# A change to a kernel

A Trainium2 kernel in raw Bass. Each change is traced through the code before it is run; then its result is given, and at the end why.

## The inputs

From the reference program:

~~~python
kernel_name = 'mk_xattn_seq_d2_seqx_r2_b4c051'
~~~

The reference program's inputs, by name, type and shape:

~~~text
x: float32 [4, 1024, 512]
ctx_1024: float32 [4, 64, 512]
L0_xattn_Wq_s: float32 [16, 512, 32]
L0_xattn_bq_s: float32 [16, 32]
L0_xattn_Wk_s: float32 [16, 512, 32]
L0_xattn_bk_s: float32 [16, 32]
L0_xattn_Wv_s: float32 [16, 512, 32]
L0_xattn_bv_s: float32 [16, 32]
L0_xattn_W1: float32 [512, 512]
L0_xattn_b1: float32 [512]
L0_xattn_g1: float32 [512]
L0_xattn_be1: float32 [512]
L0_xattn_Wq_c: float32 [16, 512, 32]
L0_xattn_bq_c: float32 [16, 32]
L0_xattn_Wk_c: float32 [16, 512, 32]
L0_xattn_bk_c: float32 [16, 32]
L0_xattn_Wv_c: float32 [16, 512, 32]
L0_xattn_bv_c: float32 [16, 32]
L0_xattn_W2: float32 [512, 512]
L0_xattn_b2: float32 [512]
L0_xattn_g2: float32 [512]
L0_xattn_be2: float32 [512]
L0_xattn_g3: float32 [512]
L0_xattn_be3: float32 [512]
L0_xattn_Wf1: float32 [512, 2048]
L0_xattn_bf1: float32 [2048]
L0_xattn_Wf2: float32 [2048, 512]
L0_xattn_bf2: float32 [512]
L1_xattn_Wt: float32 [512, 512]
L1_xattn_bt: float32 [512]
L1_xattn_Wv: float32 [512, 512]
L1_xattn_bv: float32 [512]
L1_xattn_Wg: float32 [512, 1024]
L1_xattn_bg: float32 [512]
L1_xattn_gamma: float32 [512]
L1_xattn_beta: float32 [512]
~~~

## The kernel

This version passes the check below. Parts that the changes do not touch are left out, as marked.

~~~python
import numpy as np
import concourse.bass as bass
from concourse import mybir
from contextlib import ExitStack
F32 = mybir.dt.float32
F32R = mybir.dt.float32r
BF16 = mybir.dt.bfloat16
ALU = mybir.AluOpType
ACT = mybir.ActivationFunctionType
AX = mybir.AxisListType.X
NB, T, C, H, DH = 4, 1024, 512, 16, 32
S = 64
KT = 4
EPS = 1e-5
SCALE = 1.0 / (DH ** -0.5)
NEG = -1e30
COLS = (("g1", 4), ("be1", 4), ("g2", 4), ("be2", 4), ("g3", 4), ("be3", 4), ("bq_s", 4), ("bk_s", 4), ("bv_s", 4),
        ("bq_c", 4), ("bk_c", 4), ("bf1", 16), ("bt", 4), ("bv1", 4))
class Signal:
    def __init__(self, sem, base=0):
        self.sem, self.base = sem, base
    def again(self, n):
        return Signal(self.sem, self.base + n)
class Waits:
    def __init__(self, e):
        self.e, self.passed = e, {}
    def wait_ge(self, signal, n):
        n += signal.base
        if self.passed.get(id(signal.sem), 0) < n:
            self.passed[id(signal.sem)] = n
            self.e.wait_ge(signal.sem, n)
class Space:
    pass
def three(e, dst, lhs, rhs, start, stop):
    (lh, ll), (rh, rl) = lhs, rhs
    e.matmul(dst, lh, rh, start=start, stop=False)
    e.matmul(dst, lh, rl, start=False, stop=False)
    return e.matmul(dst, ll, rh, start=False, stop=stop)
MAXU = []
# ... lines 40 to 47 left out
def spread(start, end, steps):
    steps = list(steps)
    total, done, out = sum(c for _, c in steps), 0.0, []
    for s, c in steps:
        out.append((start + (end - start) * done / total, s))
        done += c
    return out
def ln_times(b, qt, ld, lnT):
    d = lnT - ld
    out = [(ld, ("ld", b, qt))] + [(ld + (0.36 + 0.06 * i) * d, ("st", b, qt, i)) for i in range(2)]
    out += [(ld + 0.5 * d, ("va", b, qt)), (ld + 0.56 * d, ("rs", b, qt))]
    out += [(ld + (0.68 + 0.08 * i) * d, ("nm", b, qt, i)) for i in range(2)]
    for kp in range(2):
        at = lnT + 0.05 * kp
        out += [(at, ("lnT", b, qt, kp)), (at + 0.01, ("lnh", b, qt, kp)), (at + 0.03, ("lnl", b, qt, kp))]
    return out
def proj_times(g, c2, wq, start, end):
    out = [(start + (end - start) * k / 4, ("pj", g, c2, wq, k)) for k in range(KT)]
    return out + [(end, ("pjh", g, c2, wq)), (end + 0.02, ("pjl", g, c2, wq))]
def max_steps(g, c2):
    for r, (ti, h0, per, c0, w, diag) in enumerate(MAXU):
        if ti // 4 == c2:
            yield ("mx", g, r), per * w + 100
    if c2:
        yield ("mxm", g), 300
def attn_steps(g, c2):
    nj = 4 * c2 + 4
    for j in range(nj + 1):
        for i in range(4):
            if j < nj:
                yield ("sc", g, c2, j, i), 512 - max(0, 128 * (j - 4 * c2)) + 60
            else:
                yield ("none",), 240
            if i == (3 if j > 4 * c2 else 2) and j:
                yield ("pv", g, c2, j - 1), 800 * (512 - max(0, 128 * (j - 1 - 4 * c2))) / 512
    yield ("none",), 200
# ... lines 84 to 167 left out
    bank, before, last, free = {}, {}, {}, [-9.0] * 7
# ... lines 169 to 174 left out
def order2():
    T, X0 = 0.207, 16.68
    E = X0 + 28 * T
# ... lines 178 to 188 left out
    for c in range(8):
        X = X0 + 4 * T * c
# ... lines 191 to 206 left out
    for n in range(32):
        X = at2(n)
# ... lines 209 to 211 left out
        for hf in range(2):
# ... lines 213 to 228 left out
def order3():
    t = [(n - 2.2 + a, (s, n)) for n in range(4, 16) for a, s in ((-0.01, "wd"), (0, "w"))] + [(15, ("w4",)), (1.81, ("wv",))]
    for c in range(8):
        B = 17 * c
# ... lines 233 to 270 left out
def program(nc, A, out):
    top = ExitStack()
    with top:
        sems = {}
        def sem(name):
            if name not in sems:
                sems[name] = Signal(top.enter_context(nc.semaphore(name)))
            return sems[name]
        def sb(ctx, name, shape, dt=F32):
            return ctx.enter_context(nc.sbuf_tensor(name, shape, dt))
        psum = top.enter_context(nc.psum_tensor("psum", [128, 8, 512], F32))
        bank = [psum[:, i, :] for i in range(8)]
        dram = lambda name, shape: nc.dram_tensor(name, shape, F32, kind="Internal").ap()
        sa_d = dram("sa_d", [C, NB * T])
        x2_d = dram("x2_d", [NB * T, C])
        x3_d = dram("x3_d", [NB * T, C])
        wh_d, wl_d = dram("wh_d", [C, C]), dram("wl_d", [C, C])
        vp_d, wvp_d, u_d = dram("vp_d", [NB, C]), dram("wvp_d", [NB, C]), dram("u_d", [NB, C])
        rs_d = dram("rs_d", [32, 4, 512])
        gb_d, cb_d, t1_d = dram("gb_d", [1, C]), dram("cb_d", [NB, 1]), dram("t1_d", [NB * T, C])
        x_d = A["x"].rearrange("b t c -> (b t) c")
        out_d = out.rearrange("b t c -> (b t) c")
# ... lines 293 to 296 left out
        small = sb(top, "small", [128, 2, 128])
        ag = sb(top, "ag", [128, NB, 8])
        rw = sb(top, "rw", [128, NB, 8])
        sm4 = sb(top, "sm4", [128, NB, 8])
        cb = sb(top, "cb", [128, NB])
        half = sb(top, "half", [128, 8])
        col_at, n = {}, 0
        for name, width in COLS:
            col_at[name] = n
            n += width
        def col(name, k, rows=slice(0, 128)):
            return cols[rows, col_at[name] + k:col_at[name] + k + 1]
        s_half, s_const, d_cols = sem("s_half"), sem("s_const"), sem("d_cols")
        def norm_dve(e, x, o, sm, i):
            return e.tensor_scalar(o, x, sm[:, 64 + 2 * i:65 + 2 * i], sm[:, 104 + i:105 + i], ALU.subtract, ALU.mult)
        Q, Z, R = Space(), Space(), Space()
        Q.mx = sb(top, "mx", [128, 2, 64])
        Z.pl = sb(top, "pl", [128, KT, NB])
        Z.vcol = sb(top, "vcol", [128, KT, NB])
        Z.ocb = sb(top, "ocb", [NB, 1])
        with ExitStack() as ctx:
            Q.W = {nm: (sb(ctx, f"w{nm}h", [128, KT, C], F32R), sb(ctx, f"w{nm}l", [128, KT, C], F32R)) for nm in "qkv"}
# ... lines 319 to 325 left out
            with ExitStack() as early:
                Z.wt = sb(early, "wt", [128, KT, C])
                Z.wg = sb(early, "wg", [128, 8, C])
                Z.wv = sb(early, "wv1", [128, KT, C])
                Z.ct = sb(early, "ct4", [128, KT, NB, S])
                Z.wh = sb(early, "wh", [128, 2, C], F32R)
                Z.wl = sb(early, "wl", [128, 2, C], F32R)
                Z.orow = [sb(early, f"orow{i}", [NB, C]) for i in range(4)]
            Q.qs.append(sb(ctx, "qs1", [128, 4, T], F32R))
            Q.ks.append(sb(ctx, "ks1", [128, 4, T], F32R))
# ... lines 336 to 343 left out
        BO = 7
        O1 = order1()
        Q.bank, Q.before, Q.last = banks1(O1)
        O1 = [s for _, s in O1]
        Q.useA, Q.useP, Q.useM, Q.useS, Q.outS, Q.slot, Q.pv = {}, {}, {}, {}, {}, {}, {}
# ... lines 349 to 379 left out
        s_fillM, s_red, s_mxm, s_tq = sem("s_fillM"), sem("s_red"), sem("s_mxm"), sem("s_tq")
        s_fillS, s_freeS, s_pv, s_add = sem("s_fillS"), sem("s_freeS"), sem("s_pv"), sem("s_add")
        s_sao, s_rcp, s_rec, s_low = sem("s_sao"), sem("s_rcp"), sem("s_rec"), sem("s_low")
        def stk(par, w, c2):
            return d_stk[par, w, c2]
        def read(g, c2, wq):
            return Q.useS["sc", g, *((0, 3), (1, 3), (1, 7))[c2 + (c2 or wq)], 3] + 1
        def bank1(*use):
            return bank[Q.bank[use]]
        def released(w, use):
            if use[0] == "z":
# ... lines 391 to 410 left out
        def free1(w, *use):
            if Q.before[use]:
                released(w, Q.before[use])
        def over1(w, b):
            released(w, Q.last[b])
        def xn_ready(w, b, qt, k):
            w.wait_ge(s_xl1, 8 * b + 2 * qt + k // 2 + 1)
        def early_done(w):
            w.wait_ge(s_mm0, 13)
            w.wait_ge(d_out0, 16 * 5)
            for j in range(2):
                w.wait_ge(d_zm[j], 64)
        def x_rows(b, qt, i):
            return Q.xr[:, i, :] if b else Q.v[:, 2 * qt + i, :]
        def raw1(j):
            return Q.er[:, 4 * (j % 2):4 * (j % 2) + 4, :]
        def sp1(e, w):
            e.dma_start(cols[:], A["cols"]).then_inc(d_cols.sem, 16)
            for s in O1:
# ... lines 430 to 436 left out
                elif s == ("zld", 1):
                    e.dma_start(Z.ct[:], A["ctxT"].rearrange("(k p) (b s) -> p k b s", p=128, s=S)).then_inc(d_ct0.sem, 16)
                    e.dma_start(Z.wv[:], A["Wv1"].rearrange("(k p) n -> p k n", p=128)).then_inc(d_wv0.sem, 16)
                    e.dma_start(Z.orow[0][:], A["bv1r"].partition_broadcast(NB)).then_inc(d_rows.sem, 16)
                    e.dma_start(Z.orow[3][0:1, :], A["bg"].partition_broadcast(1)).then_inc(d_rows.sem, 16)
                    e.dma_start(Z.wg[:, 4:8, :], A["Wg"][C:2 * C, :].rearrange("(k p) n -> p k n", p=128)).then_inc(d_wg1.sem, 16)
# ... lines 443 to 445 left out
                elif s == ("zo", 12):
                    for u, (dst, src) in enumerate(((wvp_d, Z.orow[1]), (u_d, Z.orow[2]), (cb_d, Z.ocb))):
                        w.wait_ge(s_act0, u + 5)
                        e.dma_start(dst, src[:]).then_inc(d_out0.sem, 16)
# ... lines 450 to 478 left out
                elif s[0] == "stack":
                    _, g, c2, wq = s
                    par, ts = g % 2, slice(512 * c2, 512 * c2 + 512)
                    if g >= 2:
                        w.wait_ge(s_fillS, read(g - 2, c2, wq))
                    elif g:
                        early_done(w)
                    w.wait_ge(s_lo, 4 * g + 2 * c2 + wq + 1)
                    for r, part in enumerate(((0, 1, 0), (0, 0, 1))[wq]):
                        e.dma_start((Q.qs, Q.ks)[wq][par][32 * r:32 * r + 32, :, ts].bitcast(F32),
                                    Q.stage[2 * wq + part][:, ts].bitcast(F32)).then_inc(stk(par, wq, c2).sem, 16)
# ... lines 490 to 570 left out
        def pe1(e, w):
            w.wait_ge(s_const, 2)
            native = {}
            for m in range(4):
                native[m] = 128, C, lambda k, m=m: Z.wt[:, k, 128 * m:128 * m + 128], lambda k: Z.wg[:, k, :]
                native[4 + m] = 128, NB, lambda k, m=m: Z.wv[:, k, 128 * m:128 * m + 128], lambda k: Z.pl[:, k, :]
            native[8] = NB, C, lambda k: Z.pl[:, k, :], lambda k: Z.wv[:, k, :]
            native[9] = NB, C, lambda k: Z.vcol[:, k, :], lambda k: Z.wt[:, k, :]
            native[10] = NB, C, lambda k: Z.vcol[:, k, :], lambda k: Z.wg[:, 4 + k, :]
            native[11] = NB, 1, lambda k: Z.vcol[:, k, :], lambda k: bt[:, k:k + 1]
            native[12] = 1, C, lambda k: bt[:, k:k + 1], lambda k: Z.wg[:, k, :]
            for s in O1:
# ... lines 583 to 586 left out
                elif s[0] == "z":
                    u = s[1]
                    m, n, lhs, rhs = native[u]
                    if u < 4:
                        w.wait_ge(d_wt0, 16)
# ... lines 592 to 604 left out
                    for k in range(KT):
                        t = e.matmul(bank1("z", u)[0:m, 0:n], lhs(k), rhs(k), start=k == 0, stop=k == 3)
                    t.then_inc(s_mm0.sem, 1)
                elif s[0] == "wb":
# ... lines 609 to 626 left out
                elif s[0] == "pj":
# ... lines 628 to 632 left out
                    xn_ready(w, b, 2 * c2 + 1, k)
                    cs, ts = slice(128 * gg, 128 * gg + 128), slice(512 * c2, 512 * c2 + 512)
                    Wh, Wl = Q.W["qk"[wq]]
                    t = three(e, bank1(*s[:4]), (Wh[:, k, cs], Wl[:, k, cs]), (Q.xh[:, k, ts], Q.xl[:, k, ts]), k == 0, k == 3)
                    if k == 3:
                        t.then_inc(s_fillJ.sem, 1)
                elif s[0] == "mx":
# ... lines 640 to 645 left out
                    for v in range(per):
                        i = h0 + v
                        t = e.matmul(bank1(*s)[:, v * wd:v * wd + wd], Q.qs[par][0:96, i, 128 * ti:128 * ti + 128],
                                     Q.ks[par][0:96, i, c0:c0 + wd], start=True, stop=True)
                    t.then_inc(s_fillM.sem, 1)
                elif s[0] == "mxT":
# ... lines 652 to 657 left out
                    for ti in range(4 * c2, 4 * c2 + 4):
                        t = e.matmul(bank1(*s)[96:100, 128 * (ti % 4):128 * (ti % 4) + 128],
                                     Q.mx[:, g % 2, 32 * c2 + 4 * ti:32 * c2 + 4 * ti + 4], ident[:], start=True, stop=True)
                    t.then_inc(s_fillM.sem, 1)
                elif s[0] == "vm":
# ... lines 663 to 666 left out
                    xn_ready(w, b, st // 2, k)
                    ss = slice(128 * st, 128 * st + 128)
                    Wh, Wl = Q.W["v"]
                    t = three(e, bank1(*s[:3]), (Q.xh[:, k, ss], Q.xl[:, k, ss]), (Wh[:, k, :], Wl[:, k, :]), k == 0, k == 3)
                    if k == 3:
                        t.then_inc(s_fillA.sem, 1)
                elif s[0] == "sc":
# ... lines 674 to 685 left out
                    t = e.matmul(ps[:, off:512], Q.ks[par][0:100, i, 128 * j:128 * j + 128],
                                 Q.qs[par][0:100, i, 512 * c2 + off:512 * c2 + 512], start=True, stop=True)
                    t.then_inc(s_fillS.sem, 1)
                elif s[0] == "pv":
                    _, g, c2, j = s
                    gg, nj, off = g % 4, 4 * c2 + 4, max(0, 128 * (j - 4 * c2))
                    for i in range(4):
# ... lines 693 to 696 left out
                        h = 128 * gg + 32 * i
                        e.matmul(bank[BO][32 * i:32 * i + 32, off:512], Q.v[:, j, h:h + 32], src[:, off:512],
                                 start=j == 0, stop=j == nj - 1).then_inc(s_pv.sem, 1)
                elif s[0] == "fin":
# ... lines 701 to 704 left out
                    for i in range(4):
                        w.wait_ge(s_add, Q.slot[g, c2, 4 * c2 + 3, i] + 1)
                        t = e.matmul(bank1(*s)[32 * i:32 * i + 32, :], ones, Q.esum[c2][i][:], start=True, stop=True)
                    t.then_inc(s_fillS.sem, 1)
        def act1(e, w):
            w.wait_ge(d_cols, 16)
            for s in O1:
# ... lines 712 to 715 left out
                elif s[0] == "ze" and 9 <= s[1] <= 11:
                    u = s[1]
                    w.wait_ge(s_mm0, u + 1)
                    dst, n = ((Z.orow[1], C), (Z.orow[2], C), (Z.ocb, 1))[u - 9]
                    e.activation(dst[:], bank1("z", u)[0:NB, 0:n], ACT.Copy).then_inc(s_act0.sem, 1)
                elif s[0] == "ze" and s[1] < 4:
                    u = m = s[1]
# ... lines 723 to 795 left out
                elif s[0] == "sao":
# ... lines 797 to 800 left out
                    early_done(w)
                    e.activation(Q.sao[c2][:], bank[BO], ACT.Copy).then_inc(s_sao.sem, 1)
                elif s[0] == "fin":
                    u = Q.useS[s]
                    w.wait_ge(s_fillS, u + 1)
                    e.activation(Q.esum[s[1] % 2][0][:], bank1(*s), ACT.Copy).then_inc(s_freeS.sem, 1)
        def dve1(e, w):
# ... lines 808 to 810 left out
            for s in O1:
# ... lines 812 to 824 left out
                elif s[0] == "ze" and 4 <= s[1] < 8:
                    m = s[1] - 4
                    w.wait_ge(s_mm0, m + 5)
                    e.tensor_scalar(Z.vcol[:, m, :], bank1("z", m + 4)[:, 0:NB], col("bv1", m), None, ALU.add).then_inc(s_dve0.sem, 1)
                elif s in (("ze", 8), ("ze", 12)):
                    u = s[1]
                    n, row = (NB, Z.orow[0][:]) if u == 8 else (1, Z.orow[3][0:1, :])
                    w.wait_ge(d_rows, 32)
                    w.wait_ge(s_mm0, u + 1)
# ... lines 834 to 878 left out
                elif s[0] == "pjl":
                    _, g, c2, wq = s
                    ts = slice(512 * c2, 512 * c2 + 512)
                    w.wait_ge(s_hi, 4 * g + 2 * c2 + wq + 1)
                    w.wait_ge(s_oh, 8)
# ... lines 884 to 889 left out
                    w.wait_ge(s_fillM, u + 1)
                    if g >= 2:
                        w.wait_ge(s_fillM, Q.useM["mxT", g - 2, 1] + 1)
                    w.wait_ge(s_const, 5)
                    at = 4 * ti + h0 if diag else 32 + 4 * (ti - 4) + h0
                    if diag:
                        for v in range(per):
                            ps = bank1(*s)[:, v * wd:v * wd + wd]
                            t = e.tensor_tensor_reduce(out=ps, in0=ps, in1=mask_ts[:, 512 - wd:512], scale=1.0, scalar=-3e38,
                                                       op0=ALU.add, op1=ALU.max, accum_out=mx[:, at + v:at + v + 1])
                        t.then_inc(s_red.sem, 1)
                    else:
                        e.tensor_reduce(mx[:, at:at + 1], bank1(*s)[:, 0:wd], AX, ALU.max).then_inc(s_red.sem, 1)
                elif s[0] == "low":
                    _, g, c2, j, i = s
                    off = 128 * (j - 4 * c2)
                    ps = bank1("sc", g, c2, j, i)[:, off:off + 128]
                    w.wait_ge(s_fillS, Q.useS["sc", g, c2, j, i] + 1)
                    w.wait_ge(s_const, 6)
                    e.tensor_tensor(ps, ps, mask_st[:], ALU.add).then_inc(s_low.sem, 1)
                elif s[0] == "mxm":
                    g = s[1]
                    mx = Q.mx[:, g % 2, :]
                    w.wait_ge(s_red, len(MAXU) * g + len(MAXU))
                    e.tensor_reduce(mx[:, 48:64], mx[:, 16:48].rearrange("p (a n) -> p n a", a=2), AX, ALU.max).then_inc(s_mxm.sem, 1)
                elif s[0] == "f1":
                    f = s[1]
                    w.wait_ge(d_cmp, 16 * (f + 1))
                    e.reciprocal(cmp[f % 2], cmp[f % 2]).then_inc(s_rcp.sem, 1)
        with ExitStack() as ctx:
            R.W = {nm: (sb(ctx, f"{nm}h", [128, KT, C], F32R), sb(ctx, f"{nm}l", [128, KT, C], F32R))
                   for nm in ("W1", "Wq_c", "W2")}
            R.qh, R.ql = [sb(ctx, "qh0", [128, 4, 512], F32R)], [sb(ctx, "ql0", [128, 4, 512], F32R)]
            with ExitStack() as early:
                R.raw = [sb(early, f"raw2{j}", [128, KT, C]) for j in range(2)]
                R.wkv = sb(early, "wkv", [128, KT, C])
                R.ct = sb(early, "ctc", [128, KT, 256])
                bvc = sb(early, "bvc", [128, C])
            R.ah, R.al = sb(ctx, "ah", [128, KT, 512], F32R), sb(ctx, "al", [128, KT, 512], F32R)
            R.sx = sb(ctx, "sx", [128, 4, C])
            R.xt = [sb(ctx, "xt0", [128, 4, C])]
            R.qh.append(sb(ctx, "qh1", [128, 4, 512], F32R))
            R.ql.append(sb(ctx, "ql1", [128, 4, 512], F32R))
            R.vb = sb(ctx, "vb", [128, NB, C])
            R.pp = [sb(ctx, f"pp{p}", [128, 16, S]) for p in range(2)]
            R.kbh = sb(ctx, "kbh", [128, NB, 4, 256], F32R)
            R.kbl = sb(ctx, "kbl", [128, NB, 4, 256], F32R)
            R.xt += [sb(ctx, f"xt{p}", [128, 4, C]) for p in (1, 2)]
            R.pT = [sb(ctx, f"pT{p}", [128, 8, 128]) for p in range(2)]
            R.ch = [sb(ctx, f"ch{p}", [128, 4, 128], F32R) for p in range(2)]
            R.cl = [sb(ctx, f"cl{p}", [128, 4, 128], F32R) for p in range(2)]
            R.b1b, R.b2b = sb(ctx, "b1b", [128, C]), sb(ctx, "b2b", [128, C])
            R.nm = [sb(ctx, f"nm{p}", [128, 16]) for p in range(2)]
            R.sm = [sb(ctx, f"sm{p}", [128, 16]) for p in range(2)]
        cd = [q[:].rearrange("p h s -> p (h s)") for q in R.pp]
        R.useI, R.useT = {}, {}
        for s in O1:
            if s[0] == "2cT" or (s[0] in ("2w1", "2q") and s[3] == 0):
                R.useI[s[:3]] = len(R.useI)
            if s[0] in ("2tu", "2va2") or (s[0] == "2pr" and s[2] == 0):
                R.useT[s[:2] if s[0] == "2pr" else s] = len(R.useT)
        R.kindI, R.kindT = list(R.useI), list(R.useT)
        d_raw2, d_b12, d_ct2, d_wk2, d_bvc = ([sem("d_raw20"), sem("d_raw21")], sem("d_b12"), sem("d_ct2"), sem("d_wk2"),
                                              sem("d_bvc"))
        d_sx = sem("d_sx")
        d_xt = [[sem(f"d_xt{p}{i}") for i in range(4)] for p in range(3)]
        d_x2 = [[sem(f"d_xs{p}{i}") for i in range(4)] for p in range(3)]
        s_wh2, s_wl2, s_z2, s_cd, s_kh, s_kl, s_vb = (sem(n) for n in ("s_wh2", "s_wl2", "s_z2", "s_cd", "s_kh", "s_kl", "s_vb"))
        s_wb2, s_bw2, s_fillK = sem("s_wb2"), sem("s_bw2"), sem("s_fillK")
        s_ah, s_al, s_b1, s_x1a, s_ds2, s_rs2, s_nm2, s_b2 = (sem(n) for n in (
            "s_ah", "s_al", "s_b1", "s_x1a", "s_ds2", "s_rs2", "s_nm2", "s_b2"))
        s_fillI, s_y2, s_x2, s_qh, s_ql = (sem(n) for n in ("s_fillI", "s_y2", "s_x2", "s_qh", "s_ql"))
        s_fillP, s_mxP, s_sub, s_expP, s_sumP, s_pn = (sem(n) for n in ("s_fillP", "s_mxP", "s_sub", "s_expP", "s_sumP", "s_pn"))
        s_fillT, s_pT, s_ch, s_cl, s_x2a = (sem(n) for n in ("s_fillT", "s_pT", "s_ch", "s_cl", "s_x2a"))
        def bankI(s):
            return bank[R.useI[s[:3]] % 3]
        def bankT(s):
            return bank[5 + R.useT[s] % 3]
        def projected(w):
            w.wait_ge(s_fillJ, 64)
            w.wait_ge(s_fillA, 64)
        def stacked(w):
            for lane in d_stk.values():
                w.wait_ge(lane, 48 * 8)
        def max_done(w):
            w.wait_ge(s_red, len(MAXU) * 16)
            w.wait_ge(s_tq, 32)
        def attended(w):
            w.wait_ge(s_pv, len(Q.pv))
            w.wait_ge(s_add, len(Q.slot))
        def filledI(w, s):
            w.wait_ge(s_fillI, R.useI[s[:3]] + 1)
        def filledT(w, s):
            w.wait_ge(s_fillT, R.useT[s] + 1)
        def freeK(w, u):
            if u < 2:
                over1(w, u)
            elif u == 2:
                w.wait_ge(s_bw2, 1)
            elif u < 7:
                w.wait_ge(s_kl, 4 * (u - 2))
            else:
                w.wait_ge(s_vb, 2 * (u - 6))
        def freeI(w, u):
            if u == 2:
                over1(w, 2)
            elif u < 2:
                w.wait_ge(s_vb, 8)
            else:
                kind, c, r = R.kindI[u - 3]
                w.wait_ge({"2w1": s_x1a, "2cT": s_x2, "2q": s_ql}[kind], 4 * c + r + 1)
        def freeT(w, u):
            if u < 3:
                if u < 2:
                    over1(w, 5 + u)
                else:
                    w.wait_ge(s_sao, 32)
            else:
                kind = R.kindT[u - 3]
                if kind[0] == "2pr":
                    w.wait_ge(s_x2a, kind[1] + 1)
                elif kind[0] == "2tu":
                    w.wait_ge(s_pT, 2 * kind[1] + kind[2] + 1)
                else:
                    w.wait_ge(s_cl, kind[1] + 1)
# ... lines 1015 to 1055 left out
        def pool2(e, w, s):
            if s[0] == "2z":
# ... lines 1058 to 1060 left out
                else:
                    w.wait_ge(s_fillS, read(14, 1, 1))
                    e.memset((R.kbh, R.kbl)[s[1]][:].bitcast(F32), 0.0).then_inc(s_z2.sem, 1)
            elif s[0] == "2b1":
                _, c, i = s
# ... lines 1066 to 1089 left out
        def pe2(e, w, s):
            if s[0] == "2wb":
                freeK(w, 0)
                w.wait_ge(d_raw2[1], 64)
                for m in range(4):
                    for k in range(KT):
                        t = e.matmul(bank[0][:, m:m + 1], R.raw[1][:, k, 128 * m:128 * m + 128], col("be2", k), start=k == 0, stop=k == 3)
                t.then_inc(s_fillK.sem, 1)
            elif s[0] == "2ck":
# ... lines 1099 to 1102 left out
                for k in range(KT):
                    t = e.matmul(bank[(1 + m) % 2][:, 0:256], R.wkv[:, k, 128 * m:128 * m + 128], R.ct[:, k, :], start=k == 0, stop=k == 3)
                t.then_inc(s_fillK.sem, 1)
            elif s[0] == "2cv":
                b = s[1]
                freeK(w, 5 + b)
                w.wait_ge(s_cd, 8)
                w.wait_ge(d_wk2, 128)
                for k in range(KT):
                    at = 512 * (k % 2) + 128 * b
                    t = e.matmul(bank[(5 + b) % 2], cd[k // 2][:, at:at + 128], R.wkv[:, k, :], start=k == 0, stop=k == 3)
                t.then_inc(s_fillK.sem, 1)
            elif s[0] == "2w1":
                _, c, i, k = s
                r = slice(128 * i, 128 * i + 128)
                if k == 0:
                    freeI(w, R.useI[s[:3]])
                w.wait_ge(s_al, 4 * c + k + 1)
                w.wait_ge(s_wl2, 4)
                Wh, Wl = R.W["W1"]
                t = three(e, bankI(s), (R.ah[:, k, r], R.al[:, k, r]), (Wh[:, k, :], Wl[:, k, :]), k == 0, k == 3)
                if k == 3:
                    t.then_inc(s_fillI.sem, 1)
            elif s[0] == "2cT":
                _, c, k = s
                freeI(w, R.useI[s])
                w.wait_ge(s_nm2, 4 * c + 4)
                for i in range(4):
                    t = e.transpose(bankI(s)[:, 128 * i:128 * i + 128], R.sx[:, i, 128 * k:128 * k + 128], ident[:])
                t.then_inc(s_fillI.sem, 1)
            elif s[0] == "2q":
                _, c, m, k = s
                cs = slice(128 * m, 128 * m + 128)
                if k == 0:
                    freeI(w, R.useI[s[:3]])
                w.wait_ge(s_x2, 4 * c + k + 1)
                w.wait_ge(s_wl2, 8)
                Wh, Wl = R.W["Wq_c"]
                t = three(e, bankI(s), (Wh[:, k, cs], Wl[:, k, cs]), (R.ah[:, k, :], R.al[:, k, :]), k == 0, k == 3)
                if k == 3:
                    t.then_inc(s_fillI.sem, 1)
            elif s[0] == "2s":
                _, n, m = s
                c, i = divmod(n, 4)
                b, qp, r = c // 2, c % 2, slice(128 * i, 128 * i + 128)
                if n == 0:
                    over1(w, 3)
                    over1(w, 4)
                    w.wait_ge(s_kl, 16)
                w.wait_ge(s_sub, n)
                w.wait_ge(s_ql, 4 * c + m + 1)
                t = three(e, bank[3 + m // 2][:, 256 * (m % 2):256 * (m % 2) + 256], (R.qh[qp][:, m, r], R.ql[qp][:, m, r]),
                          (R.kbh[:, b, m, :], R.kbl[:, b, m, :]), True, True)
                if m == 3:
                    t.then_inc(s_fillP.sem, 1)
            elif s[0] == "2tu":
                _, n, hf = s
                w.wait_ge(s_pn, n + 1)
                freeT(w, R.useT[s])
                for v in range(4):
                    h = 2 * (4 * hf + v)
                    t = e.transpose(bankT(s)[:, 128 * v:128 * v + 128], R.pp[n % 2][:, h:h + 2, :].rearrange("p h s -> p (h s)"), ident[:])
                t.then_inc(s_fillT.sem, 1)
            elif s[0] == "2va2":
                n = s[1]
                w.wait_ge(s_pT, 2 * n + 2)
                w.wait_ge(s_vb, 8)
                freeT(w, R.useT[s])
                for pr in range(8):
                    t = e.matmul(bankT(s)[64 * (pr % 2):64 * (pr % 2) + 64, 128 * (pr // 2):128 * (pr // 2) + 128],
                                 R.vb[:, n // 8, 64 * pr:64 * pr + 64], R.pT[n % 2][:, pr, :], start=True, stop=True)
                t.then_inc(s_fillT.sem, 1)
            elif s[0] == "2pr":
                _, n, k = s
                p = n % 2
                if k == 0:
                    freeT(w, R.useT["2pr", n])
                    w.wait_ge(s_cl, n + 1)
                    w.wait_ge(s_wl2, 12)
                Wh, Wl = R.W["W2"]
                t = three(e, bankT(("2pr", n)), (R.ch[p][:, k, :], R.cl[p][:, k, :]), (Wh[:, k, :], Wl[:, k, :]), k == 0, k == 3)
                if k == 3:
                    t.then_inc(s_fillT.sem, 1)
        def act2(e, w, s):
            if s[0] == "2wh":
                _, j, k = s
                w.wait_ge(d_raw2[j % 2], 64 * (j // 2 + 1))
                projected(w)
                dst, src = R.W[("W1", "Wq_c", "W2")[j]][0][:, k, :], R.raw[j % 2][:, k, :]
                if j == 1:
                    e.activation(dst, src, ACT.Identity, bias=0.0, scale=col("g2", k)).then_inc(s_wh2.sem, 1)
                else:
                    e.activation(dst, src, ACT.Copy).then_inc(s_wh2.sem, 1)
            elif s[0] == "2cke":
                m = s[1]
                w.wait_ge(s_fillK, m + 2)
                w.wait_ge(s_z2, 3)
                for i in range(4):
                    r = slice(32 * i, 32 * i + 32)
                    e.activation(R.kbh[r, :, m, 64 * i:64 * i + 64], bank[(1 + m) % 2][r, 0:256].rearrange("p (b s) -> p b s", s=S),
                                 ACT.Identity, bias=col("bk_c", m, r), scale=1.0).then_inc(s_kh.sem, 1)
            elif s[0] == "2sh":
                _, c, k = s
                w.wait_ge(d_sx, 16 * (c + 1))
                if c:
                    filledI(w, ("2q", c - 1, 3))
                else:
                    w.wait_ge(s_wl2, 12)
                e.activation(R.ah[:, k, :], R.sx[:, k, :], ACT.Identity, bias=col("bv_s", k), scale=1.0).then_inc(s_ah.sem, 1)
            elif s[0] == "2nm":
                _, c, i = s
                sm = small[:, c % 2, :]
                w.wait_ge(s_rs2, 2 * c + 2)
                w.wait_ge(s_al, 4 * c + 4)
                e.activation(R.sx[:, i, :], R.xt[c % 3][:, i, :], ACT.Identity, bias=sm[:, 108 + i:109 + i],
                             scale=sm[:, 104 + i:105 + i]).then_inc(s_nm2.sem, 1)
            elif s[0] == "2cTh":
                _, c, k = s
                filledI(w, ("2w1", c, 3))
                filledI(w, ("2cT", c, k))
                e.activation(R.ah[:, k, :], bankI(("2cT", c, k)), ACT.Copy).then_inc(s_y2.sem, 1)
            elif s[0] == "2qh":
                _, c, m = s
                filledI(w, ("2q", c, m))
                w.wait_ge(s_bw2, 1)
                if c >= 2:
                    w.wait_ge(s_fillP, 4 * (c - 2) + 4)
                else:
                    attended(w)
                e.activation(R.qh[c % 2][:, m, :], bankI(("2q", c, m)), ACT.Identity, bias=col("bq_c", m), scale=1.0).then_inc(s_qh.sem, 1)
            elif s[0] == "2ex":
                n = s[1]
                w.wait_ge(s_sub, n + 1)
                e.activation(R.pp[n % 2][:], R.pp[n % 2][:], ACT.Exp, scale=SCALE).then_inc(s_expP.sem, 1)
            elif s[0] == "2te":
                _, n, hf = s
                filledT(w, ("2tu", n, hf))
                if n >= 2:
                    filledT(w, ("2va2", n - 2))
                else:
                    w.wait_ge(s_fillS, read(15, 1, 1))
                e.activation(R.pT[n % 2][:, 4 * hf:4 * hf + 4, :], bankT(("2tu", n, hf)).rearrange("p (u t) -> p u t", u=4),
                             ACT.Copy).then_inc(s_pT.sem, 1)
            elif s[0] == "2ch":
                n = s[1]
                filledT(w, ("2va2", n))
                if n >= 2:
                    filledT(w, ("2pr", n - 2))
                e.activation(R.ch[n % 2][:], bankT(("2va2", n)).rearrange("p (k t) -> p k t", k=4), ACT.Copy).then_inc(s_ch.sem, 1)
        def dve2(e, w, s):
            if s[0] == "2wl":
                _, j, k = s
                Wh, Wl = R.W[("W1", "Wq_c", "W2")[j]]
                src = R.raw[j % 2][:, k, :]
                w.wait_ge(s_wh2, 4 * j + k + 1)
                if j == 1:
                    e.scalar_tensor_tensor(Wl[:, k, :], src, col("g2", k), Wh[:, k, :].bitcast(F32),
                                           ALU.mult, ALU.subtract).then_inc(s_wl2.sem, 1)
                else:
                    e.tensor_tensor(Wl[:, k, :], src, Wh[:, k, :].bitcast(F32), ALU.subtract).then_inc(s_wl2.sem, 1)
            elif s[0] == "2bw":
                w.wait_ge(s_fillK, 1)
                at = col_at["bq_c"]
                e.tensor_tensor(cols[:, at:at + 4], bank[0][:, 0:4], cols[:, at:at + 4], ALU.add).then_inc(s_bw2.sem, 1)
            elif s[0] == "2cd":
                w.wait_ge(d_ct2, 16)
                stacked(w)
                for k in range(KT):
                    for j in range(2):
                        dst = cd[k // 2][:, 512 * (k % 2):512 * (k % 2) + 512].rearrange("p (b j s) -> p b j s", j=2, s=S)
                        e.tensor_copy(dst[:, :, j, :], R.ct[:, k, :].rearrange("p (b s) -> p b s", s=S)).then_inc(s_cd.sem, 1)
            elif s[0] == "2ckl":
                m = s[1]
                for i in range(4):
                    r = slice(32 * i, 32 * i + 32)
                    dh, dl = (q[r, :, m, 64 * i:64 * i + 64] for q in (R.kbh, R.kbl))
                    w.wait_ge(s_kh, 4 * m + i + 1)
                    e.scalar_tensor_tensor(dl, bank[(1 + m) % 2][r, 0:256].rearrange("p (b s) -> p b s", s=S), col("bk_c", m, r),
                                           dh.bitcast(F32), ALU.add, ALU.subtract).then_inc(s_kl.sem, 1)
            elif s[0] == "2cve":
                b = s[1]
                w.wait_ge(s_fillK, 6 + b)
                w.wait_ge(s_z2, 1)
                w.wait_ge(d_bvc, 16)
                for j in range(2):
                    r = slice(64 * j, 64 * j + 64)
                    o, i0, i1 = (q.rearrange("p (h j d) -> p h j d", j=2, d=DH)[:, :, j, :]
                                 for q in (R.vb[r, b, :], bank[(5 + b) % 2][r, :], bvc[r, :]))
                    e.tensor_tensor(o, i0, i1, ALU.add).then_inc(s_vb.sem, 1)
            elif s[0] == "2sl":
                _, c, k = s
                w.wait_ge(s_ah, 4 * c + k + 1)
                e.scalar_tensor_tensor(R.al[:, k, :], R.sx[:, k, :], col("bv_s", k), R.ah[:, k, :].bitcast(F32),
                                       ALU.add, ALU.subtract).then_inc(s_al.sem, 1)
            elif s[0] == "2x1":
                _, c, i = s
                x = R.xt[c % 3][:, i, :]
                filledI(w, ("2w1", c, i))
                w.wait_ge(s_b1, 4 * c + i + 1)
                e.tensor_tensor(x, bankI(("2w1", c, i)), x, ALU.add).then_inc(s_x1a.sem, 1)
            elif s[0] == "2st":
                _, c, i = s
                sm = small[:, c % 2, :]
                if c >= 2:
                    w.wait_ge(s_rs2, 2 * c - 2)
                w.wait_ge(s_x1a, 4 * c + i + 1)
                e.bn_stats(sm[:, 6 * i:6 * i + 6], R.xt[c % 3][:, i, :]).then_inc(s_ds2.sem, 1)
                w.wait_ge(s_ds2, 10 * c + 2 * i + 1)
                e.bn_aggr(sm[:, 64 + 2 * i:66 + 2 * i], sm[:, 6 * i:6 * i + 6]).then_inc(s_ds2.sem, 1)
            elif s[0] == "2va":
                c = s[1]
                sm = small[:, c % 2, :]
                w.wait_ge(s_ds2, 10 * c + 8)
                stats = sm[:, 64:72].rearrange("p (t a) -> p t a", a=2)
                e.tensor_scalar(sm[:, 96:100], stats[:, :, 1], EPS, None, ALU.add).then_inc(s_ds2.sem, 1)
                e.tensor_scalar(sm[:, 100:104], stats[:, :, 0], -1.0, None, ALU.mult).then_inc(s_ds2.sem, 1)
            elif s[0] == "2cTl":
                _, c, k = s
                w.wait_ge(s_y2, 4 * c + k + 1)
                e.tensor_tensor(R.al[:, k, :], bankI(("2cT", c, k)), R.ah[:, k, :].bitcast(F32), ALU.subtract).then_inc(s_x2.sem, 1)
            elif s[0] == "2ql":
                _, c, m = s
                w.wait_ge(s_qh, 4 * c + m + 1)
                e.scalar_tensor_tensor(R.ql[c % 2][:, m, :], bankI(("2q", c, m)), col("bq_c", m), R.qh[c % 2][:, m, :].bitcast(F32),
                                       ALU.add, ALU.subtract).then_inc(s_ql.sem, 1)
            elif s[0] == "2mx":
# ... lines 1329 to 1331 left out
                if n >= 2:
                    w.wait_ge(s_pn, n - 1)
                e.tensor_reduce(R.nm[n % 2][:], sc, AX, ALU.max, negate=True).then_inc(s_mxP.sem, 1)
            elif s[0] == "2sb":
                n = s[1]
# ... lines 1337 to 1362 left out
        F = Space()
# ... lines 1364 to 1417 left out
        def ring3(s):
            u = F.use[s]
            return bank[u if u < 3 else (u + 1) % 4]
        tail = len(R.useT)
        acc = [bank[4]] + [bank[5 + u % 3] for u in range(tail - 3, tail)]
        def filled(w, s):
            w.wait_ge(s_fill3, F.use[s] + 1)
# ... lines 1425 to 1439 left out
        def over2(w, n):
            if n < 4:
                filledI(w, ("2q", 7, 3))
            elif n == 6:
                w.wait_ge(s_fillP, 28)
            else:
                filledT(w, ("2pr", 31))
                if n == 7:
                    for i in range(4):
                        w.wait_ge(d_x2[1][i], 48)
        def y_free(w, s):
            u = F.y[s]
            if u >= 2:
                kind, c, k = F.ykind[u - 2]
                if kind == "cTh":
                    w.wait_ge(s_x3, 8 * c + 2 * k + 2)
                else:
                    w.wait_ge(s_h3, 32 * c + 2 * k + 2)
            return F.yb[u % 2]
        def weight3(n):
            u = n // 2
            shape = "p (k n) -> p k n"
            raw, hi, lo = (q.rearrange(shape, k=2 if n % 2 else 4) for q in (F.raw[n % 4][:], piece[n][0][:], piece[n][1][:]))
            if n % 2 == 0:
                return raw, hi, lo, A["Wf1"][:, 256 * u:256 * u + 256].rearrange("(k p) n -> p k n", p=128)
            return raw, hi, lo, A["Wf2"][256 * u:256 * u + 256, :].rearrange("(k p) n -> p k n", p=128)
        def split7(c, i):
            return (F.th[i], F.tl[i]) if i < 2 else (th7[i - 2], tl7[i - 2]) if c == 7 else (F.th[i % 2], F.tl[i % 2])
        def tile7(j):
            bk = acc[j] if j < 4 else ring3(("gm", 7, j - 4))
            return bk, F.xt[j // 4][:, j % 4, :], rw[:, 3, j:j + 1], small[:, j % 2, :]
        def spent(w, m):
            w.wait_ge(s_out3, 4 * (16 * 7 + m) + 4)
        def sp3(e, w, s):
# ... lines 1474 to 1501 left out
            elif s[0] == "w4":
# ... lines 1503 to 1506 left out
                e.dma_start(F.gb[:], gb_d[0, :].partition_broadcast(128)).then_inc(d_gb4.sem, 16)
                for j, nm in enumerate(("gamma", "beta")):
                    e.dma_start(F.rows[:, j, :], A[nm].partition_broadcast(128)).then_inc(d_rows4.sem, 16)
            elif s[0] == "ag":
                _, c, i = s
                r0 = 512 * c + 128 * i
                if c >= 6:
                    return
                w.wait_ge(s_o3, 4 * c + i + 1)
                e.dma_start(x3_d[r0:r0 + 128, :], F.xt[c % 2][:, i, :]).then_inc(d_fs[c % 2][i].sem, 16)
            elif s[0] == "t1":
                _, c, i = s
                r0 = 512 * c + 128 * i
                if c >= 6:
                    return
                w.wait_ge(s_t1, 4 * c + i + 1)
                e.dma_start(t1_d[r0:r0 + 128, :], F.xt[c % 2][:, i, :]).then_inc(d_fs[c % 2][i].sem, 16)
            elif s[0] == "rl":
                b = s[1]
                if b + 1 < NB:
                    w.wait_ge(s_ag, 8 * b + 8)
                    e.dma_start(F.wvb[:], wvp_d[b + 1, :].partition_broadcast(128)).then_inc(d_wvb.sem, 16)
# ... lines 1529 to 1597 left out
        def pe3(e, w, s):
# ... lines 1599 to 1605 left out
            elif s[0] == "h":
                _, c, m = s
                n, cs = 2 * (m // 2), slice(128 * (m % 2), 128 * (m % 2) + 128)
                raw, f1h, f1l, src = weight3(n)
                free3(w, F.use[s])
                w.wait_ge(s_wl3, n + 1)
                for k in range(KT):
                    w.wait_ge(s_x3, 8 * c + 2 * k + 2)
                    t = three(e, ring3(s), (f1h[:, k, cs], f1l[:, k, cs]), (F.ah[:, k, :], F.al[:, k, :]), k == 0, k == 3)
                t.then_inc(s_fill3.sem, 1)
            elif s[0] == "o":
# ... lines 1617 to 1621 left out
                for i in range(4):
# ... lines 1623 to 1626 left out
                    elif m == 0:
                        freeT(w, tail + i - 1)
                    r = slice(128 * i, 128 * i + 128)
                    three(e, acc[i], (F.hh[m % 2][:, r], F.hl[m % 2][:, r]), (f2h[:, m % 2, :], f2l[:, m % 2, :]),
                          m == 0, m == 15).then_inc(s_out3.sem, 1)
            elif s[0] == "gT":
# ... lines 1633 to 1638 left out
            elif s[0] == "gm":
# ... lines 1640 to 1644 left out
                for k in range(KT):
                    t = three(e, ring3(s), (th[:, k, :], tl[:, k, :]), (F.wh[:, k, :], F.wl[:, k, :]), k == 0, k == 3 and c < 7)
                if c == 7:
                    w.wait_ge(d_gb4, 16)
                    t = e.matmul(ring3(s), ident[:], F.gb[:], start=False, stop=False)
                t.then_inc(s_fill3.sem, 1)
            elif s[0] == "q1":
# ... lines 1652 to 1654 left out
                if i == 3:
                    w.wait_ge(s_qd, 3)
                e.matmul(acc[i], ident[:], gate[:, i, :], start=True, stop=False)
            elif s[0] == "qT":
                w.wait_ge(s_o3, 32)
                w.wait_ge(s_rt, 17)
                e.matmul(acc[3][0:1, 0:128], sm4[:, 3, 0:1], ident[:], start=True, stop=True).then_inc(s_qp.sem, 1)
            elif s[0] == "qb":
                w.wait_ge(s_qd, 1)
                w.wait_ge(s_te, 1)
                e.matmul(acc[3][:, 128:129], one7[0:1, :], qrow[0:1, 0:1], start=True, stop=True).then_inc(s_qp.sem, 1)
            elif s[0] == "qs":
                w.wait_ge(s_qd, 2)
                w.wait_ge(s_rta, 4)
                e.matmul(acc[3][:, 129:130], one7[:], sm4[:, 3, 3:4], start=True, stop=True).then_inc(s_qp.sem, 1)
            elif s[0] == "q2":
                j = s[1]
                w.wait_ge(s_dg, j - 1)
                w.wait_ge(d_uv, 128)
                e.matmul(tile7(j)[0], diag[:, j, :], F.ub[:], start=False, stop=True).then_inc(s_z7.sem, 1)
        def act3(e, w, s):
            if s[0] == "w":
# ... lines 1677 to 1737 left out
        def dve3(e, w, s):
# ... lines 1739 to 1832 left out
            elif s[0] == "qm":
                w.wait_ge(s_qp, 1)
                spent(w, 3)
                e.tensor_reduce(qrow[0:1, 0:1], acc[3][0:1, 0:128], AX, ALU.max, negate=True).then_inc(s_qd.sem, 1)
            elif s[0] == "qn":
                w.wait_ge(s_qp, 2)
# ... lines 1839 to 1917 left out
        def _(e):
            w = Waits(e)
            pe1(e, w)
            for s in O3:
                pe3(e, w, s)
        @block.scalar
        def _(e):
            w = Waits(e)
            act1(e, w)
            for s in O3:
                act3(e, w, s)
        @block.vector
        def _(e):
            w = Waits(e)
            dve1(e, w)
            for s in O3:
                dve3(e, w, s)
        @block.gpsimd
        def _(e):
            w = Waits(e)
            pool1(e, w)
            for s in O3:
                pool3(e, w, s)
        @block.sync
        def _(e):
            w = Waits(e)
            sp1(e, w)
            for s in O3:
                sp3(e, w, s)
            w.wait_ge(d_eo[0], 16 * 24)
            w.wait_ge(d_eo[1], 16 * 8)
def kernel(**inputs):
# ... lines 1950 to 1978 left out
    for n, a in lay.items():
        a = _np.ascontiguousarray(a)
        arrays[f"in_{n}"] = a
        aps[n] = nc.dram_tensor(f"in_{n}", a.shape, _mybir.dt.from_np(a.dtype), kind="ExternalInput").ap()
    out = nc.dram_tensor("out_0", (4, 1024, 512), _mybir.dt.float32, kind="ExternalOutput").ap()
# ... lines 1984 to 1987 left out
~~~

## The check

Each version is built for the chip and then run in the instruction-level simulator with its race detector on. The run must end, and the outputs must be finite and agree with the reference within bounds. A version can fail by a data race, a semaphore race, a deadlock, NaN or inf, wrong values, a read of memory that it has not written, or a refusal by the build. The simulator fills memory that was never written with NaN and refuses most reads of bytes that still belong to an earlier tile.

## Change 1, to the kernel above

~~~diff
--- before.py
+++ after.py
@@ -932,8 +932,9 @@
             R.ql.append(sb(ctx, "ql1", [128, 4, 512], F32R))
             R.vb = sb(ctx, "vb", [128, NB, C])
             R.pp = [sb(ctx, f"pp{p}", [128, 16, S]) for p in range(2)]
-            R.kbh = sb(ctx, "kbh", [128, NB, 4, 256], F32R)
-            R.kbl = sb(ctx, "kbl", [128, NB, 4, 256], F32R)
+            R.kbh = sb(ctx, "kbh", [128, NB, 4, 128], F32R)
+            R.kbl = sb(ctx, "kbl", [128, NB, 4, 128], F32R)
+            sb(ctx, "gap2", [128, 4096])
             R.xt += [sb(ctx, f"xt{p}", [128, 4, C]) for p in (1, 2)]
             R.pT = [sb(ctx, f"pT{p}", [128, 8, 128]) for p in range(2)]
             R.ch = [sb(ctx, f"ch{p}", [128, 4, 128], F32R) for p in range(2)]
@@ -961,6 +962,8 @@
         s_fillI, s_y2, s_x2, s_qh, s_ql = (sem(n) for n in ("s_fillI", "s_y2", "s_x2", "s_qh", "s_ql"))
         s_fillP, s_mxP, s_sub, s_expP, s_sumP, s_pn = (sem(n) for n in ("s_fillP", "s_mxP", "s_sub", "s_expP", "s_sumP", "s_pn"))
         s_fillT, s_pT, s_ch, s_cl, s_x2a = (sem(n) for n in ("s_fillT", "s_pT", "s_ch", "s_cl", "s_x2a"))
+        def place(h):
+            return 8 * (h // 2 % 2) + 2 * (h // 4) + h % 2
         def bankI(s):
             return bank[R.useI[s[:3]] % 3]
         def bankT(s):
@@ -1151,8 +1154,10 @@
                     w.wait_ge(s_kl, 16)
                 w.wait_ge(s_sub, n)
                 w.wait_ge(s_ql, 4 * c + m + 1)
-                t = three(e, bank[3 + m // 2][:, 256 * (m % 2):256 * (m % 2) + 256], (R.qh[qp][:, m, r], R.ql[qp][:, m, r]),
-                          (R.kbh[:, b, m, :], R.kbl[:, b, m, :]), True, True)
+                for z, (lhs, rhs) in enumerate(((R.qh, R.kbh), (R.qh, R.kbl), (R.ql, R.kbh))):
+                    for a in range(2):
+                        pair = slice(64 * a, 64 * a + 64)
+                        t = e.matmul(bank[3 + a][:, 128 * m:128 * m + 128], lhs[qp][pair, m, r], rhs[pair, b, m, :], start=z == 0, stop=z == 2)
                 if m == 3:
                     t.then_inc(s_fillP.sem, 1)
             elif s[0] == "2tu":
@@ -1160,7 +1165,7 @@
                 w.wait_ge(s_pn, n + 1)
                 freeT(w, R.useT[s])
                 for v in range(4):
-                    h = 2 * (4 * hf + v)
+                    h = place(2 * (4 * hf + v))
                     t = e.transpose(bankT(s)[:, 128 * v:128 * v + 128], R.pp[n % 2][:, h:h + 2, :].rearrange("p h s -> p (h s)"), ident[:])
                 t.then_inc(s_fillT.sem, 1)
             elif s[0] == "2va2":
@@ -1199,7 +1204,7 @@
                 w.wait_ge(s_z2, 3)
                 for i in range(4):
                     r = slice(32 * i, 32 * i + 32)
-                    e.activation(R.kbh[r, :, m, 64 * i:64 * i + 64], bank[(1 + m) % 2][r, 0:256].rearrange("p (b s) -> p b s", s=S),
+                    e.activation(R.kbh[r, :, m, 64 * (i % 2):64 * (i % 2) + 64], bank[(1 + m) % 2][r, 0:256].rearrange("p (b s) -> p b s", s=S),
                                  ACT.Identity, bias=col("bk_c", m, r), scale=1.0).then_inc(s_kh.sem, 1)
             elif s[0] == "2sh":
                 _, c, k = s
@@ -1275,7 +1280,7 @@
                 m = s[1]
                 for i in range(4):
                     r = slice(32 * i, 32 * i + 32)
-                    dh, dl = (q[r, :, m, 64 * i:64 * i + 64] for q in (R.kbh, R.kbl))
+                    dh, dl = (q[r, :, m, 64 * (i % 2):64 * (i % 2) + 64] for q in (R.kbh, R.kbl))
                     w.wait_ge(s_kh, 4 * m + i + 1)
                     e.scalar_tensor_tensor(dl, bank[(1 + m) % 2][r, 0:256].rearrange("p (b s) -> p b s", s=S), col("bk_c", m, r),
                                            dh.bitcast(F32), ALU.add, ALU.subtract).then_inc(s_kl.sem, 1)
~~~

### Trace

1. Hunks, in order.
 - Allocation: `kbh` and `kbl` shrink from `[128, NB, 4, 256]` to `[128, NB, 4, 128]`, and an unnamed-in-Python tensor `gap2` `[128, 4096]` follows.
 - New helper `place(h)`.
 - `2s`: one K=128, N=256 triple becomes six K=64, N=128 matmuls into `bank[3 + a]` at columns `128 * m`.
 - `2tu`: the head index into `R.pp` goes through `place`.
 - `2cke`: the column of `kbh` becomes `64 * (i % 2)`.
 - `2ckl`: the same column for `kbh` and `kbl`.
 No semaphore or wait is altered.

2. Space and addresses. Before, each tensor took 4·4·256·4 = 16384 bytes per partition, 32768 together. Now each takes 8192, and `gap2` takes 4096·4 = 16384: 8192 + 8192 + 16384 = 32768. The total is equal, and `R.xt` 1 and 2, `pT`, `ch` and the rest keep their addresses if allocation follows the order of calls. Calling X the start, `kbh` is X..X+8K, `kbl` X+8K..X+16K, and the gap fills the rest.

3. Does the moved `kbl` meet live bytes of the first phase? It now lies in what was the upper half of `kbh`. Both are first written by `e.memset((R.kbh, R.kbl)[s[1]][:].bitcast(F32), 0.0)` after `w.wait_ge(s_fillS, read(14, 1, 1))`. That branch serves both tensors with one wait, so bytes that `kbh`'s memset could take under that wait can be taken by `kbl`'s under the same one. The union of the two is a subset of the old union. The suspicion closes on that wait.

4. Are the written bytes initialised before use? `2cke` waits `s_z2` 3, which needs the two memsets as well as the third zeroing whose branch is partly left out. `[:]` follows the new shape, so all 128 columns of each (b, m) are zeroed. `2ckl` waits `s_kh` 4m+i+1 per slice, hence is also behind the memsets. Nothing writes or reads `gap2`.

5. Contents of the K matrices.
 - m=0, i=0: rows 0:32, columns 0:64. i=1: rows 32:64, columns 64:128. i=2: rows 64:96, columns 0:64. i=3: rows 96:128, columns 64:128.
 - m=3 repeats this in its own block.
 No two i share both rows and columns, so no slice overwrites another. Within rows 0:64 the matrix is block diagonal for heads 4m and 4m+1; within rows 64:128 for 4m+2 and 4m+3. The complement stays zero from the memset. The output view is `[32, 4, 64]`, equal to the input `"p (b s) -> p b s"`, for the activation and for both operands of `scalar_tensor_tensor`.

6. The new matmuls: shapes. `lhs[qp][pair, m, r]` is 64 × 128, and `rhs[pair, b, m, :]` is 64 × 128, both from the same start partition 0 or 64. Output is `[128, 128]` fp32, 512 bytes. At m=3 the columns are 384:512, ending exactly at the bank. Start partitions 0 and 64 are legal row positions by the Trainium skill's TensorE page, which takes the row tile from where the operands start in SBUF. Dtypes are F32R on both sides, as before.

7. Arithmetic. The enumeration gives (qh, kbh), (qh, kbl), (ql, kbh), the same three products as `three`. The old contraction over 128 rows for heads 4m and 4m+1 met zeros in rows 64:128, so dropping those rows changes no score. The same holds for a=1.

8. Does a `start` clear another open group? For m=0 the order is z0a0 → bank 3 start, z0a1 → bank 4 start, z1a0, z1a1, z2a0, z2a1. Each bank has only one group open: bank 3 opens at z=0,a=0 and closes at z=2,a=0. At m=1 the start in bank 3 clears bits over the whole bank, but columns 0:128 are already finished and only bits are cleared, not data. m=2 and m=3 behave alike. Interleaving across two banks is harmless.

9. Can two row tiles collide? The Trainium skill's PSUM page warns that TensorE writes from different row tiles into one bank and quadrant raise an error. Here rows 0:64 always go to bank 3 and rows 64:128 always to bank 4, because `a` selects both `pair` and `bank[3 + a]`. For m=1 the a=0 tile again uses bank 3. The two tiles never share a bank. Other phase-two PE work uses `bankI` (0 to 2) and `bankT` (5 to 7), so full-array work interleaved between m steps does not enter these banks.

10. Bank 4 is now written at m=0, earlier than before. Is it free? At n=0 the code runs `over1(w, 3)` and `over1(w, 4)` outside any test on m, so both first-phase users are covered before m=0. At n=1, m=0 `w.wait_ge(s_sub, n)` requires one finished subtraction; at n=31 it requires 31. The body of `2sb` is partly left out, but its count is per n, as `2ex` waits `s_sub` n+1 before it exponentiates all of `R.pp`. A release for one n therefore covers all sixteen positions and both banks.

11. Completion. `s_fillP` is incremented on the last matmul of m=3, z=2, a=1. The a=0 matmuls may overlap in the array, but the TensorE page states that matmuls start and end in program order, also for concurrent tiles, so that increment covers bank 3. Its count stays one per n: the `s_fillP` waits in `2qh`, 4(c-2)+4, and in `over2`, 28, keep their meaning. The reads of `qh`, `ql` and the K matrices finish by the same increment.

12. Position of heads. Head h has m=h//4, a=h//2%2, and column 128m+64(h%2) in bank 3+a. In units of 64 this is 8a+2m+h%2, which is `place(h)`. Trials: h=0→0, h=2→8, h=4→2, h=6→10, h=14→14, h=15→15. All sixteen are distinct. The `2mx` view and the later softmax lines are partly left out; the printed `tensor_reduce` yields one value per group into a 16-wide `R.nm`, and the softmax is per group, so a permutation of groups passes through it.

13. Does `2tu` undo the permutation? hf=0: v=0..3 gives heads 0, 2, 4, 6 → h = 0, 8, 2, 10. hf=1: heads 8, 10, 12, 14 → 4, 12, 6, 14. Each `h:h+2` holds the two adjacent heads, since `place(h+1)=place(h)+1` for even h, and the greatest slice is 14:16. The output at `128 * v` is pair 4hf+v in natural order. `2te` copies it to `R.pT` at that index, and `2va2` pairs it with `64 * pr` of `R.vb`. Nothing after this needs changing. `cd` uses `R.pp` for the context copy, before scores, with no head index.

14. Phase-three tensors that overlay X..X+32K are partly left out. One that relied on an early release of a batch slice could meet the new batch stride of 2048 bytes instead of 4096. The printed `over2` shows releases by `2q`, `s_fillP` 28 or the last `2pr`, and no release by a batch of `kbh`. No printed line makes this fail.

15. Weighing. Layout, accumulation, waits and the head permutation agree, and no fault was found. The riskiest new access is the early write to bank 4 from the second row tile at m=0; it closes on `w.wait_ge(s_sub, n)`, with `over1(w, 4)` at n=0, and on `bank[3 + a]` keeping the row tiles apart. A small risk remains in the unseen overlay waits and in builder rules for F32R at K=64. The forecast is a pass.

Verdict before the run: it passes the check (chance of passing: 88 in 100).

### Result

The version passed the check. It also gave the right result on a Trainium2 chip.

## Why change 1 passed

A near version failed with a data race:

~~~text
RaceCondition: Single-core race (core 0)
WRITE(b1b) without proper synchronization with prior op READ(ks1) which is PE instruction #3770, but this WRITE is only synchronized with PE instructions through #3766. The current op is SDMA packets on HWDGE queue of SP (qSPDynamicHW) engines 0,1,2,3,4,5,6,7,8,9,10,11,12,13,14,15 (#402 on engine 0).
Prior Instruction I-5675 :  PE Matmult wait:S[s_red]>=670 out=[dt.float32@psum_set+2560:[[4096, 128], [1, 512]]] in=[dt.float32r@ks1_set:[[4096, 96], [1, 512]], dt.float32r@qs1_set+768:[[4096, 96], [1, 128]]] start_tensor_calc=True stop_tensor_calc=True tile_size=(128, 128) tile_position=(0, 0)  update:S[s_fillM]++1
[cut]
~~~

From that version to this one:

~~~diff
--- before.py
+++ after.py
@@ -935,4 +935,5 @@
             R.kbh = sb(ctx, "kbh", [128, NB, 4, 128], F32R)
             R.kbl = sb(ctx, "kbl", [128, NB, 4, 128], F32R)
+            sb(ctx, "gap2", [128, 4096])
             R.xt += [sb(ctx, f"xt{p}", [128, 4, C]) for p in (1, 2)]
             R.pT = [sb(ctx, f"pT{p}", [128, 8, 128]) for p in range(2)]
~~~

The place that breaks most easily is the address of everything allocated after `kbl`. Shrinking `kbh` and `kbl` frees 2 · 8192 = 16384 bytes per partition, and `sb(ctx, "gap2", [128, 4096])` puts back 4096 · 4 = 16384. With it, `xt1`, `xt2`, `pT`, `ch`, `cl`, `b1b` and `b2b` keep the places for which the unchanged waits were chosen.

The near version differs only by lacking that line. Those tensors then sit 16384 bytes lower. Its message reports a WRITE of `b1b`, by a DMA on the SP queue, against a READ of `ks1` by a PE matmul that increments `s_fillM`. The read covers 96 partitions of `ks1`, which fits the `"mx"` matmul over `Q.ks[par][0:96, ...]`. The write was ordered with PE only through #3766, while the read is #3770. So `b1b` had slid onto bytes of `ks1` that its wait does not cover. The wait before the `b1b` load is in left-out lines; the rule, that the write of a reused byte must be ordered after its last reader, comes from the message.

The regrouped matmuls also hold: `bank[3 + a]` keeps the two row tiles in separate banks, and `place` matches the new score order.

The trace in hindsight. The forecast was right. Step 2 decided it: 8192 + 8192 + 16384 = 32768 bytes, equal to the old total, so later tensors do not move. The recount agrees. Step 15 ranks the wrong place as riskiest: "The riskiest new access is the early write to bank 4"; the near version shows that the access most easily broken is the load of `b1b` over `ks1`, held by `gap2`. Steps 12, 6 and 8 hold on recount: `place`, the columns up to 512 and the single open group per bank. Steps 4, 10, 12 and 14 rested partly on left-out lines (the third zeroing, `2sb`, `2mx`, the phase-three overlays); the pass and the chip run settle those doubts, and the builder doubt about F32R at K=64.

To carry over. When a change shrinks tensors in a stack of overlaid SBUF allocations, add up the bytes before each later tensor: if the sum changes, each later tensor's first write must be ordered after the last readers of the bytes it now takes.
